# Attention operand stacks: row order, DMA shapes, semaphore counts and the point in the schedule where each stack load is issued

A Trainium2 kernel in raw Bass, reviewed for correctness before it was run.

## The reference

~~~python
import numpy as np
import jax
import jax.numpy as jnp
def _softmax(x, axis=-1):
    return jax.nn.softmax(x, axis=axis)
def _gelu(x):
    return jax.nn.gelu(x, approximate=True)
def _silu(x):
    return jax.nn.silu(x)
def _sigmoid(x):
    return jax.nn.sigmoid(x)
def _layernorm(x, axis=-1, eps=1e-05):
    m = jnp.mean(x, axis=axis, keepdims=True)
    v = jnp.var(x, axis=axis, keepdims=True)
    return (x - m) / jnp.sqrt(v + eps)
def _scatter_add(tgt, idx, src, axis=0):
    return tgt.at[idx].add(src)
def _segment_sum(src, seg, n):
    return jax.ops.segment_sum(src, seg, n)
kernel_name = 'mk_seq_preln_d1_jaxref_r4_bb7288'
def setup_inputs(seed: int=0):
    np.random.seed(seed)
    _w = jnp.asarray
    def _L0_attn_setup():
        import jax, jax.numpy as jnp
        import numpy as np
        import math
        IN_DIM = 256
        LATENT_DIM = 64
        OUT_DIM = 256
        def _kaiming(key, fan_out, fan_in):
            std = math.sqrt(2.0 / fan_in)
            return jax.random.normal(key, (fan_out, fan_in), dtype=jnp.float32) * std
        key = jax.random.key(seed)
        kx, kt, kp, kg = jax.random.split(key, 4)
        x = jax.random.normal(kx, (8, 1024, IN_DIM), dtype=jnp.float32)
        W_theta = _kaiming(kt, LATENT_DIM, IN_DIM)
        W_phi = _kaiming(kp, LATENT_DIM, IN_DIM)
        W_g = _kaiming(kg, OUT_DIM, IN_DIM)
        return {'x': x, 'W_theta': W_theta, 'W_phi': W_phi, 'W_g': W_g}
    _L0_attn_in = _L0_attn_setup()
    def _L0_ffn_setup():
        import jax, jax.numpy as jnp
        import numpy as np
        HID = 256
        NH = 16
        NKV = 4
        HD = HID // NH
        E = 8
        TOPK = 2
        FFN = 512
        EPS = 1e-05
        THETA = 10000.0
        def _rmsnorm(x, w):
            var = jnp.mean(x * x, axis=-1, keepdims=True)
            return x * jax.lax.rsqrt(var + EPS) * w
        def _rope_tables(S):
            inv_freq = 1.0 / THETA ** (jnp.arange(0, HD, 2, dtype=jnp.float32) / HD)
            freqs = jnp.arange(S, dtype=jnp.float32)[:, None] * inv_freq[None, :]
            emb = jnp.concatenate([freqs, freqs], axis=-1)
            return (jnp.cos(emb), jnp.sin(emb))
        def _apply_rope(t, cos, sin):
            t1, t2 = jnp.split(t, 2, axis=-1)
            rot = jnp.concatenate([-t2, t1], axis=-1)
            return t * cos[None, :, None, :] + rot * sin[None, :, None, :]
        key = jax.random.key(seed)
        ks = jax.random.split(key, 6)
        B, S = (1, 512)
        x = jax.random.normal(ks[0], (B, S, HID), dtype=jnp.float32)
        wqkv = jax.random.normal(ks[1], ((NH + 2 * NKV) * HD, HID), dtype=jnp.float32) * 0.02
        wo = jax.random.normal(ks[2], (HID, NH * HD), dtype=jnp.float32) * 0.02
        gate_w = jax.random.normal(ks[3], (E, HID), dtype=jnp.float32) * 0.02
        w13 = jax.random.normal(ks[4], (E, 2 * FFN, HID), dtype=jnp.float32) * 0.02
        w2 = jax.random.normal(ks[5], (E, HID, FFN), dtype=jnp.float32) * 0.02
        return {'x': x, 'ln1_w': jnp.ones((HID,), jnp.float32), 'ln2_w': jnp.ones((HID,), jnp.float32), 'wqkv': wqkv, 'wo': wo, 'gate_w': gate_w, 'w13': w13, 'w2': w2}
    _L0_ffn_in = _L0_ffn_setup()
    _d = {'L0_attn_x': _L0_attn_in['x'], 'L0_attn_W_theta': _L0_attn_in['W_theta'], 'L0_attn_W_phi': _L0_attn_in['W_phi'], 'L0_attn_W_g': _L0_attn_in['W_g'], 'L0_ffn_ln1_w': _L0_ffn_in['ln1_w'], 'L0_ffn_ln2_w': _L0_ffn_in['ln2_w'], 'L0_ffn_wqkv': _L0_ffn_in['wqkv'], 'L0_ffn_wo': _L0_ffn_in['wo'], 'L0_ffn_gate_w': _L0_ffn_in['gate_w'], 'L0_ffn_w13': _L0_ffn_in['w13'], 'L0_ffn_w2': _L0_ffn_in['w2']}
    _x0 = _d['L0_attn_x']
    _d['L0_attn_x'] = jax.random.normal(jax.random.fold_in(jax.random.key(seed), 1), (4, 1024, 256), dtype=_x0.dtype)
    del _x0
    return _d
def reference(L0_attn_x, L0_attn_W_theta, L0_attn_W_phi, L0_attn_W_g, L0_ffn_ln1_w, L0_ffn_ln2_w, L0_ffn_wqkv, L0_ffn_wo, L0_ffn_gate_w, L0_ffn_w13, L0_ffn_w2):
    def _L0_attn_ref(x, W_theta, W_phi, W_g):
        import jax, jax.numpy as jnp
        import numpy as np
        import math
        IN_DIM = 256
        LATENT_DIM = 64
        OUT_DIM = 256
        def _kaiming(key, fan_out, fan_in):
            std = math.sqrt(2.0 / fan_in)
            return jax.random.normal(key, (fan_out, fan_in), dtype=jnp.float32) * std
        theta_x = jnp.einsum('bnf,lf->bnl', x, W_theta)
        phi_x = jnp.einsum('bnf,lf->bnl', x, W_phi)
        fun_g_x = jnp.einsum('bnf,of->bno', x, W_g)
        scale = 1.0 / math.sqrt(IN_DIM)
        att = jnp.einsum('bnl,bml->bnm', theta_x, phi_x) * scale
        return jnp.einsum('bnm,bmo->bno', att, fun_g_x)
    def _L0_ffn_ref(x, ln1_w, ln2_w, wqkv, wo, gate_w, w13, w2):
        import jax, jax.numpy as jnp
        import numpy as np
        HID = 256
        NH = 16
        NKV = 4
        HD = HID // NH
        E = 8
        TOPK = 2
        FFN = 512
        EPS = 1e-05
        THETA = 10000.0
        def _rmsnorm(x, w):
            var = jnp.mean(x * x, axis=-1, keepdims=True)
            return x * jax.lax.rsqrt(var + EPS) * w
        def _rope_tables(S):
            inv_freq = 1.0 / THETA ** (jnp.arange(0, HD, 2, dtype=jnp.float32) / HD)
            freqs = jnp.arange(S, dtype=jnp.float32)[:, None] * inv_freq[None, :]
            emb = jnp.concatenate([freqs, freqs], axis=-1)
            return (jnp.cos(emb), jnp.sin(emb))
        def _apply_rope(t, cos, sin):
            t1, t2 = jnp.split(t, 2, axis=-1)
            rot = jnp.concatenate([-t2, t1], axis=-1)
            return t * cos[None, :, None, :] + rot * sin[None, :, None, :]
        B, S, _ = x.shape
        h = _rmsnorm(x, ln1_w)
        qkv = jnp.einsum('bsh,oh->bso', h, wqkv)
        q = qkv[..., :NH * HD].reshape(B, S, NH, HD)
        k = qkv[..., NH * HD:(NH + NKV) * HD].reshape(B, S, NKV, HD)
        v = qkv[..., (NH + NKV) * HD:].reshape(B, S, NKV, HD)
        cos, sin = _rope_tables(S)
        q = _apply_rope(q, cos, sin)
        k = _apply_rope(k, cos, sin)
        groups = NH // NKV
        k = jnp.repeat(k, groups, axis=2)
        v = jnp.repeat(v, groups, axis=2)
        scale = HD ** (-0.5)
        scores = jnp.einsum('bqhd,bkhd->bhqk', q, k) * scale
        causal = jnp.tril(jnp.ones((S, S), dtype=bool))
        scores = jnp.where(causal[None, None], scores, jnp.finfo(scores.dtype).min)
        probs = jax.nn.softmax(scores, axis=-1)
        attn = jnp.einsum('bhqk,bkhd->bqhd', probs, v).reshape(B, S, NH * HD)
        x = x + jnp.einsum('bso,ho->bsh', attn, wo)
        h = _rmsnorm(x, ln2_w).reshape(-1, HID)
        T = h.shape[0]
        logits = jnp.einsum('th,eh->te', h, gate_w)
        rprobs = jax.nn.softmax(logits.astype(jnp.float32), axis=-1)
        topw, topi = jax.lax.top_k(rprobs, TOPK)
        topw = topw / jnp.sum(topw, axis=-1, keepdims=True)
        wfull = jnp.zeros((T, E), jnp.float32).at[jnp.arange(T)[:, None], topi].set(topw)
        wfull = wfull.astype(h.dtype)
        out = jnp.zeros((T, HID), h.dtype)
        for e in range(E):
            w1 = w13[e, :FFN]
            w3 = w13[e, FFN:]
            g = jax.nn.silu(h @ w1.T) * (h @ w3.T)
            out = out + jnp.einsum('tf,hf->th', g, w2[e]) * wfull[:, e:e + 1]
        return x + out.reshape(B, S, HID)
    x = L0_attn_x
    x = x + _L0_attn_ref(_layernorm(x, axis=-1), L0_attn_W_theta, L0_attn_W_phi, L0_attn_W_g)
    x = x + _L0_ffn_ref(_layernorm(x, axis=-1), L0_ffn_ln1_w, L0_ffn_ln2_w, L0_ffn_wqkv, L0_ffn_wo, L0_ffn_gate_w, L0_ffn_w13, L0_ffn_w2)
    return x
_drawn_inputs = setup_inputs
def setup_inputs(seed=0):
    import zlib
    import numpy as np
    out = dict(_drawn_inputs(seed))
    spreads = {'L0_ffn_ln1_w': (1.0, 0.6), 'L0_ffn_ln2_w': (1.0, 0.6)}
    factors = {'L0_ffn_wqkv': 8.0,
     'L0_ffn_wo': 8.0,
     'L0_ffn_gate_w': 8.0,
     'L0_ffn_w13': 8.0,
     'L0_ffn_w2': 8.0}
    for name, (base, spread) in spreads.items():
        noise = np.random.default_rng([zlib.crc32(name.encode()), seed]).standard_normal(out[name].shape)
        drawn = base * np.exp(spread * noise) if base else spread * noise
        out[name] = jnp.asarray(drawn.astype(out[name].dtype))
    for name, factor in factors.items():
        out[name] = (out[name] * factor).astype(out[name].dtype)
    return out
~~~

## The kernel before

This version passed the check below.

Parts that the change does not touch are left out, as marked.

~~~python
from contextlib import ExitStack
import numpy as np
import concourse.bass as bass
from concourse import mybir
F32 = mybir.dt.float32
BF16 = mybir.dt.bfloat16
I32 = mybir.dt.int32
U32 = mybir.dt.uint32
ALU = mybir.AluOpType
ACT = mybir.ActivationFunctionType
AX = mybir.AxisListType
P = 128
NBATCH, SEQ, D = 4, 1024, 256
KD = D // P
TPB = SEQ // P
NTILE = NBATCH * TPB
LATENT = 64
NH, NKV, HD = 16, 4, 16
GRP = NH // NKV
QK = (NH + NKV) * HD
QKV = (NH + 2 * NKV) * HD
NE, TOPK, FFN = 8, 2, 512
KF = FFN // P
EPS = 1e-5
CH = 512
QR = SEQ // CH
TPR = CH // P
THETA = 10000.0
HK = NKV * HD // 2
KPARTS = (3, 2, 1)
STACK = sum(KPARTS) * HD
NMAX = 2
MASKED = -1e38
NSTACK = 3
GROUPS = ((0, 1, 2), (3,))
RW = D + 2
NOWHERE = 1 << 20
PAD_BLOCKS = 4
NROW = max(len(g) for g in GROUPS) * TPB
NBLK, NYOUT = 7, 4
def n_blocks(batches):
    return (TOPK * len(batches) * SEQ + NE * (P - 1)) // P
NB = [n_blocks(g) for g in GROUPS]
WORK = [(gi, c) for gi in range(len(GROUPS)) for c in range(NB[gi])]
HEAD_GROUPS = [(b, g) for b in range(NBATCH) for g in range(NKV)]
# ... lines 46 to 55 left out
RSQRT_STEPS = 12
# ... lines 57 to 59 left out
def plan():
# ... lines 61 to 178 left out
    def route(gi):
# ... lines 180 to 185 left out
        for s in range(TOPK):
            yield ("weight", gi, s)
            for c in range(len(GROUPS[gi]) * TPB):
                yield ("scatter", gi, s, c)
                yield from pause((6, 1)[gi])
# ... lines 191 to 198 left out
    def fill_rows():
        for gi in range(len(GROUPS)):
            for i in range(-(-NB[gi] // PAD_BLOCKS)):
                yield ("fill", gi, i)
    def sides(b):
        if b:
            yield from closing(b - 1)
        if b + 1 < NBATCH:
            yield from project(b + 1)
        else:
            yield from route(0)
            for x in range(EARLY, NE):
                yield ("w2", x)
    put(("pair",))
    drain(project(0))
    put(("stack", 0, 1))
    drain(max_pass(0, 0, 0))
    late, filling = max_pass(0, 0, 1), fill_rows()
# ... lines 217 to 230 left out
    for n, (b, g) in enumerate(HEAD_GROUPS):
        if g == 0:
            side, side_rate = sides(b), {0: 1.0, NBATCH - 1: 3.0}.get(b, 1.8)
        work = both(b, g) if n else first_group()
        ahead = both_max(*HEAD_GROUPS[n + 1]) if n + 1 < len(HEAD_GROUPS) else iter(())
        ahead_due = side_due = 0.0
        for k, step in enumerate(work):
            if step:
                put(step)
            if n == 0 and (advance(late) or advance(late)):
                continue
            if b == NBATCH - 1 and k % 8 == 0:
                advance(background)
            if k % 20 == 0:
                advance(filling)
            ahead_due += 0.83
            side_due += side_rate
            while ahead_due >= 1:
                advance(ahead)
                ahead_due -= 1
            while side_due >= 1:
                advance(side)
                side_due -= 1
            advance_norms()
            if k == 45 and n + 2 < len(HEAD_GROUPS):
                if g == 2 and b + 1 < NBATCH:
                    drain(side)
                put(("stack", *HEAD_GROUPS[n + 2]))
        drain(ahead)
    while held:
        put(held_pv())
    drain(side)
    drain(background)
    put(("experts",))
    def last_side():
        yield from closing(NBATCH - 1)
        yield from route(1)
    def experts():
        n = len(WORK)
        for w in range(4):
            put(("fetch", w))
        put(("blockT", 0))
        for w in range(n + 1):
            if w < n:
                put(("up", w, 0))
                yield w
            if w >= 1:
                put(("gatedT", w - 1))
            if w + 1 < n:
# ... lines 280 to 290 left out
    for w in experts():
        advance_norms()
        side_due += 1.6
        while side_due >= 1 and w < NB[0] - 6:
            advance(side)
            side_due -= 1
# ... lines 297 to 299 left out
EARLY = (KD * D * 2 + KD * QKV + TPB * D + TPB * NKV * 32 + 2 * CH) // (KF * D)
class Queue:
    def __init__(self, engine, sem):
        self.engine, self.sem, self.passed = engine, sem, {}
    def wait_ge(self, name, n):
        if n > self.passed.get(name, 0):
            self.passed[name] = n
            self.engine.wait_ge(self.sem[name], n)
def slot(name, depth, m, parts=1):
    return f"{name}{m % depth}", 16 * parts * (m // depth + 1)
def mega_kernel(nc, x, wtheta, wphi, wgT, ln1, ln2, wqkvT, woT, gateT, w13T, w2T,
                rope_q, rope_k, eye, tri, ids, out):
    with ExitStack() as ctx:
# ... lines 313 to 317 left out
        def sb(name, shape, dt=F32):
            return ctx.enter_context(nc.sbuf_tensor(name, shape, dt))[:]
# ... lines 320 to 393 left out
        for gi, mem in enumerate((route_a, probs_mem)):
            nt = len(GROUPS[gi]) * TPB
            n8 = nt * NE
            routing.append(carve(mem, [8, 8, n8, n8, n8, n8, n8, 4 * nt, 2 * nt, 8 * NE, NB[gi] + 1]))
        def hot(gi):
            return routing[gi][6].bitcast(BF16)[:, 0:len(GROUPS[gi]) * TPB * NE]
        def places(gi):
            nt = len(GROUPS[gi]) * TPB
            wk, wts = routing[gi][8], routing[gi][7]
            return (wk[:, 0:nt], wk[:, nt:2 * nt]), (wts[:, 0:nt], wts[:, nt:2 * nt])
        bank = [ctx.enter_context(nc.psum_tensor(f"bank{i}", [P, CH], F32))[:] for i in range(8)]
# ... lines 405 to 414 left out
        for step in order:
            if step[0] == "experts":
                banks, taken = [6, 7], 0
            if step[0] not in emptied or step[0] == "gram" and step[2]:
                continue
            i = banks[taken % len(banks)]
            taken += 1
            turn[step] = bank[i], free.get(i)
            free[i] = emptied[step[0]](step)
        recips = nc.dram_tensor("recips", [NBATCH * NKV * QR, GRP, CH], F32, kind="Internal").ap()
        parts = [nc.dram_tensor(f"qk_parts{b}", [3, QK, SEQ], BF16, kind="Internal").ap() for b in range(NBATCH)]
        rows = [nc.dram_tensor(f"routed{i}", [n * P, RW], F32, kind="Internal").ap() for i, n in enumerate(NB)]
        x_v = x.rearrange("b (j p) d -> b p j d", p=P)
        out_t = out.rearrange("b (j p) d -> (b j) p d", p=P)
        out_rows = out.rearrange("b n d -> (b n) d")
        def kview(w):
            return w.rearrange("(k p) n -> p k n", p=P)
        def q_rows(b, qp):
            return parts[b][qp, 0:NH * HD, :].rearrange("(i g h) t -> g i h t", g=NKV, h=GRP)
        names = ["load_eye", "load_latent", "load_wg", "load_wqkv", "load_rope", "load_tri", "load_ids", "load_ln2", "load_wo", "load_gate",
                 "x_half0", "x_half1", "set", "ids2", "first_stack0", "first_stack1", "stack0", "stack1", "stack2",
                 "pair_mm", "xnT_mm", "gram_mm", "square_mm", "x1_mm", "hT_mm", "v_mm", "k_mm", "q1_mm", "q2_mm", "max_mm", "maxT_mm",
                 "score_mm", "pv_mm", "wo_mm", "h2T_mm", "gate_mm", "rank_mm", "blockT_mm", "up_mm", "gatedT_mm", "down_mm",
                 "pair_out", "xnT_out", "gram_out", "square_out", "hT_out", "v_out", "split_hi", "split_mid", "exp", "pv_out", "h2T_out",
                 "weight_exp", "silu", "gatedT_out",
                 "const", "wqkv", "stats", "aggr", "norm1", "xn", "x1", "stats2", "aggr2", "norm2", "h", "rope", "split_sum", "split_res", "split_lo",
                 "max", "mxc", "neg", "recip", "norm", "x2", "stats3", "aggr3", "norm3", "h2", "logits", "route", "rank_out", "weight",
                 "blockT_out", "gated", "y", "mask", "base", "add_out"]
        for name, depth in (("split_store", 4), ("max_load", 2), ("sums_load", 2), ("recips_store", 2), ("spread", 2), ("pack", 2),
                            ("base_store", 4), ("w13_load", 4), ("w2_load", 4), ("block_load", 6), ("pad_store", 2), ("scatter", 6)):
            names += [f"{name}{i}" for i in range(depth)]
        sem = {n: ctx.enter_context(nc.semaphore(n)) for n in names}
        def buffer_loaded(q, b, g, r):
            n = b * NKV + g
            if n == 0:
                for c in range(r + 1):
                    q.wait_ge(f"first_stack{c}", 16 * (len(KPARTS) + sum(KPARTS)))
            else:
                q.wait_ge(f"stack{n % NSTACK}", 16 * 2 * len(KPARTS) * (n // NSTACK + (n % NSTACK > 0)))
        def landed(q, name, depth, n):
            for m in range(max(n - depth, 0), n):
                q.wait_ge(*slot(name, depth, m))
        def split_unit(b, c, u):
            return (b * QR + c) * 3 + u
        def chunk(b, g, r):
            return (b * NKV + g) * QR + r
        def scatters(gi):
            return sum(TOPK * len(g) * TPB for g in GROUPS[:gi + 1])
        def routed(gi, part):
            n = sum(sum(route_steps(i)) for i in range(gi))
            first, second = route_steps(gi)
            return n + {"hot": first, "places": first + 3 + NE + 14, "all": first + second}[part]
        block = ctx.enter_context(nc.Block())
        @block.sync
        def _(e):
            q = Queue(e, sem)
            def load_x(b):
                for i in range(2):
                    half = slice(i * TPB // 2, (i + 1) * TPB // 2)
                    q.wait_ge(f"x_half{i}", 16 * b)
                    if b > 1:
# ... lines 476 to 483 left out
            e.dma_start(ln1_s, ln1.rearrange("(k p) -> p k", p=P), allow_slow_non_contiguous=True).then_inc(sem["load_wqkv"], 16)
            for dst, src in ((cosT, rope_q[0]), (sinT, rope_q[1]), (cosK[0:NKV * HD, :], rope_k[0]), (sinK[0:NKV * HD, :], rope_k[1])):
                e.dma_start(dst, src).then_inc(sem["load_rope"], 16)
            e.dma_start(tri_in.rearrange("p (a b) -> p a b", a=2), tri).then_inc(sem["load_tri"], 16)
# ... lines 488 to 491 left out
            def projected():
                q.wait_ge("square_mm", last["square"])
                q.wait_ge("v_mm", last["v"])
                q.wait_ge("q2_mm", last["q2_mm"])
                q.wait_ge("split_lo", last["k_mm"] * 3)
                q.wait_ge("rope", 7 * last["k_mm"])
                landed(q, "split_store", 4, last["k_mm"] * 3)
            for step in order:
                stage, *at = step
                if stage == "load_x" and at[0]:
                    load_x(at[0])
                elif stage == "split" and at[3] == 4:
                    b, c, u, _ = at
                    m, cols = split_unit(b, c, u), slice(c * CH, (c + 1) * CH)
                    r0, n = ((NH * HD, 2 * HK), (0, P), (P, P))[u]
                    q.wait_ge(*slot("split_store", 4, m - 4))
                    q.wait_ge("split_mid", m + 1)
                    q.wait_ge("split_lo", m + 1)
                    e.dma_start(parts[b][:, r0:r0 + n, cols].rearrange("s r t -> r s t"), splits[m % 2][0:n]).then_inc(sem[f"split_store{m % 4}"], 16)
                elif stage == "first_stack":
                    c, = at
                    cols, to = slice(c * CH, (c + 1) * CH), 0
                    landed(q, "split_store", 4, 3 * (c + 1))
                    for qp, nk in enumerate(KPARTS):
                        e.dma_start(stack[0][to:to + nk * HD, GRP, cols], parts[0][0:nk, NH * HD:QK:NKV, cols]).then_inc(sem[f"first_stack{c}"], 16)
                        for _ in range(nk):
                            e.dma_start(stack[0][to:to + HD, 0:GRP, cols], q_rows(0, qp)[0][:, :, cols]).then_inc(sem[f"first_stack{c}"], 16)
                            to += HD
                elif stage == "stack":
                    b, g = at
                    n, to = b * NKV + g, 0
                    s = stack[n % NSTACK]
                    landed(q, "split_store", 4, 3 * QR * (b + 1))
                    if n >= NSTACK:
                        done = n - NSTACK
                        q.wait_ge("score_mm", nth["score", done // NKV, done % NKV, QR - 1, SEQ // P - 1, GRP - 1])
                        q.wait_ge("max_mm", nth["max", done // NKV, done % NKV, QR - 1, len(max_units(QR - 1)) - 1])
                    for qp, nk in enumerate(KPARTS):
                        rows_to = slice(to, to + nk * HD)
                        to += nk * HD
                        e.dma_start(s[rows_to, 0:GRP, :].rearrange("p h t -> p (h t)"),
                                    q_rows(b, qp)[g].rearrange("i h t -> i (h t)").unsqueeze(0).broadcast_to([nk, HD, GRP * SEQ])
                                    ).then_inc(sem[f"stack{n % NSTACK}"], 16)
                        e.dma_start(s[rows_to, GRP, :], parts[b][0:nk, NH * HD + g:QK:NKV, :]).then_inc(sem[f"stack{n % NSTACK}"], 16)
                elif stage == "maxT":
                    b, g, r = at
                    m, s = chunk(b, g, r), stack[(b * NKV + g) % NSTACK]
                    q.wait_ge(*slot("max_load", 2, m - 2, 8))
                    q.wait_ge("neg", 3 * nth[step])
                    for c in range(NMAX):
                        for hh in range(GRP):
                            e.dma_start(s[STACK + c:STACK + c + 1, hh, r * CH:(r + 1) * CH], mneg_parts[hh * TPR:(hh + 1) * TPR, c, :]
                                        ).then_inc(sem[f"max_load{m % 2}"], 16)
                elif stage == "sums":
                    m = chunk(*at)
                    q.wait_ge("pv_out", m + 1)
                    q.wait_ge(*slot("recips_store", 2, m - 2))
                    e.dma_start(sums[m % 2], heads_out[m % 2][HD:P:32, :]).then_inc(sem[f"sums_load{m % 2}"], 16)
                elif stage == "recip":
                    m = chunk(*at)
                    q.wait_ge("recip", m + 1)
                    e.dma_start(recips[m].rearrange("h (p c) -> (h p) c", c=sums[0].shape[1]), sums[m % 2]).then_inc(sem[f"recips_store{m % 2}"], 16)
                elif stage == "spread":
                    m = chunk(*at)
                    q.wait_ge(*slot("recips_store", 2, m))
                    q.wait_ge("const", 4)
                    q.wait_ge("norm", m)
                    e.dma_start(recip_rows, recips[m].unsqueeze(1).broadcast_to([GRP, 32, CH])).then_inc(sem[f"spread{m % 2}"], 16)
                elif stage == "norm":
                    b, g, r = at
                    m = chunk(b, g, r)
                    k, row = divmod(g * GRP * HD, P)
                    q.wait_ge("norm", m + 1)
                    q.wait_ge(*slot("pack", 2, m - 2, GRP))
                    q.wait_ge("wo_mm", TPB * b)
                    for hh in range(GRP):
                        e.dma_start(attnT[row + hh * HD:row + (hh + 1) * HD, k, r * CH:(r + 1) * CH], heads_out[m % 2][32 * hh:32 * hh + HD, :]
                                    ).then_inc(sem[f"pack{m % 2}"], 16)
                elif stage == "base":
                    b, j = at
                    m = b * TPB + j
                    q.wait_ge(*slot("base_store", 4, m - 4))
                    q.wait_ge("base", m + 1)
                    e.dma_start(out_t[m], x1[b % 2][:, j]).then_inc(sem[f"base_store{m % 4}"], 16)
                elif stage == "fill":
                    gi, i = at
                    m = nth[step] - 1
                    to = rows[gi].rearrange("(n p) c -> p n c", p=P)[:, i * PAD_BLOCKS:min((i + 1) * PAD_BLOCKS, NB[gi])]
                    q.wait_ge(*slot("pad_store", 2, m - 2))
                    q.wait_ge("set", 2)
                    e.dma_start(to, pad.unsqueeze(1).broadcast_to([P, to.shape[1], RW])).then_inc(sem[f"pad_store{m % 2}"], 16)
                elif stage == "w13":
                    k, ex = at
                    m = nth[step] - 1
                    projected()
                    q.wait_ge(*slot("w13_load", 4, m - 4))
                    e.dma_start(w13_s[:, k, ex * 2 * FFN:(ex + 1) * 2 * FFN], w13T[k * P:(k + 1) * P, ex, :]).then_inc(sem[f"w13_load{m % 4}"], 16)
                elif stage == "w2":
                    ex, = at
                    m = nth[step] - 1
                    projected()
                    q.wait_ge(*slot("w2_load", 4, m - 4))
                    landed(q, "base_store", 4, (NBATCH - 1) * TPB)
                    q.wait_ge("pv_mm", nth["pv", NBATCH - 2, NKV - 1, QR - 1, SEQ // P - 1])
                    if ex >= EARLY:
                        q.wait_ge("route", routed(0, "all"))
# ... lines 598 to 603 left out
                elif stage == "fetch":
# ... lines 605 to 607 left out
                    if w >= 6:
                        q.wait_ge(*slot("block_load", 6, w - 6))
                    if w >= NBLK:
                        q.wait_ge("blockT_mm", w - NBLK + 1)
                        q.wait_ge("y", w - NBLK + 1)
                        q.wait_ge("add_out", 16 * (w - NBLK + 1))
                    e.dma_start(blocks[w % NBLK], rows[gi][c * P:(c + 1) * P, :]).then_inc(sem[f"block_load{w % 6}"], 16)
            q.wait_ge("add_out", 16 * len(WORK))
            landed(q, "base_store", 4, NTILE)
        @block.gpsimd
        def _(e):
# ... lines 619 to 631 left out
            for v in v1:
                setting()
                e.memset(v[:, :, :, HD:HD + 1], 1.0).then_inc(sem["set"], 1)
            for s in stack:
                setting()
                e.memset(s[STACK:STACK + NMAX, GRP, :], 1.0).then_inc(sem["set"], 1)
            setting()
            q.wait_ge("load_ids", 16)
# ... lines 640 to 646 left out
            for step in order:
# ... lines 648 to 678 left out
                elif stage == "scatter":
                    gi, s, c = at
                    m = nth[step] - 1
                    t = GROUPS[gi][0] * TPB + c
                    q.wait_ge(*slot("scatter", 6, m - 6))
                    q.wait_ge("weight", nth["weight", gi, s])
                    landed(q, "pad_store", 2, sum(-(-n // PAD_BLOCKS) for n in NB[:gi + 1]))
# ... lines 686 to 688 left out
                elif stage == "down":
# ... lines 690 to 694 left out
                    e.indirect_dma_start(out_rows, bass.IndirectOffsetOnAxis(ap=blocks[w % NBLK].bitcast(I32)[:, D:D + 1], axis=0), youts[w % NYOUT], None,
                                         bounds_check=NBATCH * SEQ - 1, oob_is_err=False, compute_op=ALU.add).then_inc(sem["add_out"], 16)
            q.wait_ge("add_out", 16 * len(WORK))
        @block.scalar
        def _(e):
            q = Queue(e, sem)
            for step in order:
# ... lines 702 to 720 left out
                elif stage == "v":
# ... lines 722 to 724 left out
                    if b > 1:
                        q.wait_ge("pv_mm", nth["pv", b - 2, NKV - 1, QR - 1, SEQ // P - 1])
                    e.activation(v1[b % 2][:, :, :, 0:HD], turn[step][0].rearrange("p (t g c) -> p t g c", t=TPB, g=NKV), ACT.Copy
                                 ).then_inc(sem["v_out"], 1)
                elif stage == "split" and at[3] in (1, 3):
                    b, c, u, i = at
                    m, n = split_unit(b, c, u), (2 * HK, P, P)[u]
                    if i == 1:
                        q.wait_ge("split_sum", m + 1)
                        q.wait_ge(*slot("split_store", 4, m - 2))
                        e.activation(splits[m % 2][0:n, 0], qk32[0:n], ACT.Copy).then_inc(sem["split_hi"], 1)
                    else:
                        q.wait_ge("split_res", m + 1)
                        e.activation(splits[m % 2][0:n, 1], qres[0:n], ACT.Copy).then_inc(sem["split_mid"], 1)
                elif stage == "score":
# ... lines 740 to 742 left out
                    q.wait_ge("pv_mm", m - 1)
                    e.activation(probs[m % 2][:, hh, q0:CH], turn[step][0][:, q0:CH], ACT.Exp, scale=float(HD) ** -0.5).then_inc(sem["exp"], 1)
                elif stage == "pv":
                    b, g, r, kt = at
                    if kt == (r + 1) * TPR - 1:
                        m = chunk(b, g, r)
                        q.wait_ge("pv_mm", nth[step])
                        q.wait_ge(*slot("pack", 2, m - 2, GRP))
                        e.activation(heads_out[m % 2], pv_bank, ACT.Copy).then_inc(sem["pv_out"], 1)
                elif stage == "h2T":
# ... lines 753 to 771 left out
        def _(e):
# ... lines 773 to 827 left out
            def route(gi):
# ... lines 829 to 861 left out
                in_chain(n)
                e.tensor_tensor(e1v, iota_e, q1.unsqueeze(2).broadcast_to([P, nt, NE]), ALU.is_equal).then_inc(sem[n], 1)
                yield
                in_chain(n)
                e.tensor_tensor(e2v, iota_e, q2.unsqueeze(2).broadcast_to([P, nt, NE]), ALU.is_equal).then_inc(sem[n], 1)
                yield
                in_chain(n)
# ... lines 869 to 915 left out
                in_chain(n)
                e.scalar_tensor_tensor(posv, startb.unsqueeze(1).broadcast_to([P, nt, NE]), float(P), posv, ALU.mult, ALU.add).then_inc(sem[n], 1)
                yield
                in_chain(n)
# ... lines 920 to 952 left out
            for step in order:
# ... lines 954 to 981 left out
                elif stage == "x1":
# ... lines 983 to 985 left out
                    q.wait_ge("xn", TPB * (b + 1))
                    e.tensor_tensor(to, grid(turn[step][0], 2), to, ALU.add).then_inc(sem["x1"], 1)
                elif stage == "stats2":
                    b, j = at
# ... lines 990 to 1006 left out
                elif stage == "k_mm":
                    b, c = at
                    cols, n, bk = slice(c * CH, (c + 1) * CH), split_unit(b, c, 0), turn[step][0]
                    lo, hi = slice(0, HK), slice(HK, 2 * HK)
                    q.wait_ge("k_mm", nth[step])
                    q.wait_ge("load_rope", 64)
                    q.wait_ge("split_sum", n)
                    e.tensor_tensor(rot1[0:2 * HK], bk[0:2 * HK, :], cosK[0:2 * HK, cols], ALU.mult).then_inc(sem["rope"], 1)
                    e.tensor_tensor(rot2[lo], bk[hi, :], sinK[lo, cols], ALU.mult).then_inc(sem["rope"], 1)
                    e.tensor_tensor(rot2[hi], bk[lo, :], sinK[hi, cols], ALU.mult).then_inc(sem["rope"], 1)
                elif stage == "q2_mm":
                    b, c = at
                    cols, n = slice(c * CH, (c + 1) * CH), split_unit(b, c, 0)
                    first, second = turn["q1_mm", b, c][0], turn[step][0]
                    q.wait_ge("q1_mm", nth[step])
                    q.wait_ge("q2_mm", nth[step])
                    q.wait_ge("split_sum", n - 1)
                    e.tensor_tensor(rot3, first, cosT[:, cols], ALU.mult).then_inc(sem["rope"], 1)
                    e.tensor_tensor(rot4, second, sinT[:, cols], ALU.mult).then_inc(sem["rope"], 1)
                    q.wait_ge("split_sum", n + 1)
                    e.tensor_tensor(rot1, second, cosT[:, cols], ALU.mult).then_inc(sem["rope"], 1)
                    e.tensor_tensor(rot2, first, sinT[:, cols], ALU.mult).then_inc(sem["rope"], 1)
                elif stage == "split" and at[0] == 0 and at[3] in (0, 4):
                    b, c, u, i = at
                    m, n = split_unit(b, c, u), (2 * HK, P, P)[u]
                    r1, r2 = rots[u == 1]
                    sp3 = splits[m % 2]
                    if i == 0:
                        q.wait_ge("rope", 7 * (b * QR + c) + (3, 5, 7)[u])
                        q.wait_ge("split_res", m)
                        e.tensor_tensor(qk32[0:n], r1[0:n], r2[0:n], (ALU.add, ALU.subtract, ALU.add)[u]).then_inc(sem["split_sum"], 1)
                    else:
                        q.wait_ge("split_mid", m + 1)
                        e.tensor_tensor(sp3[0:n, 2], qres[0:n], sp3[0:n, 1], ALU.subtract).then_inc(sem["split_lo"], 1)
                elif stage == "max":
                    b, g, r, u = at
                    j, k0, w, hs, diag, half = max_units(r)[u]
                    to = mx[:, half, :].rearrange("p (h j) -> p h j", h=GRP)[:, hs[0]:hs[-1] + 1, j % TPR]
                    q.wait_ge("max_mm", nth[step])
                    m = chunk(b, g, r)
                    q.wait_ge("maxT_mm", m if r else m - 1)
                    q.wait_ge("mxc", m // QR)
                    e.tensor_reduce(to, turn[step][0][:, 0:len(hs) * w].rearrange("p (h k) -> p h k", h=len(hs)), AX.X, ALU.max).then_inc(sem["max"], 1)
                elif stage == "maxT":
                    b, g, r = at
                    m, bk = chunk(b, g, r), turn[step][0]
                    if r:
                        q.wait_ge("max", nth["max", b, g, r, len(max_units(r)) - 1])
                        q.wait_ge("maxT_mm", m)
                        e.tensor_tensor(mxc, mx[:, 0], mx[:, 1], ALU.max).then_inc(sem["mxc"], 1)
                    q.wait_ge("maxT_mm", m + 1)
                    e.tensor_scalar(mneg, bk[0:16, 0:P], -1.0, None, ALU.mult).then_inc(sem["neg"], 1)
                    q.wait_ge("neg", 3 * m + 1)
                    if m:
                        q.wait_ge(*slot("max_load", 2, m - 1, 8))
                    e.tensor_copy(mneg_parts[:, 0], mneg).then_inc(sem["neg"], 1)
                    q.wait_ge("neg", 3 * m + 2)
                    e.tensor_tensor(mneg_parts[:, 1], mneg, mneg_parts[:, 0], ALU.subtract).then_inc(sem["neg"], 1)
                elif stage == "recip":
                    m = chunk(*at)
                    q.wait_ge(*slot("sums_load", 2, m))
                    e.reciprocal(sums[m % 2], sums[m % 2]).then_inc(sem["recip"], 1)
                elif stage == "norm":
                    m = chunk(*at)
                    q.wait_ge(*slot("spread", 2, m))
                    e.tensor_tensor(heads_out[m % 2], heads_out[m % 2], recip_rows, ALU.mult).then_inc(sem["norm"], 1)
                elif stage == "wo":
                    b, j = at
                    o, t = b % 2, b * TPB + j
                    hr = hrow[:, t % NROW, 0:D]
                    q.wait_ge("norm2", (2 * RSQRT_STEPS + 4) * (b + 1))
                    q.wait_ge("x2", 2 * t)
                    e.tensor_scalar(yrow, x1[o][:, j], mean1[:, o, j:j + 1], rstd[:, o, j:j + 1], ALU.subtract, ALU.mult).then_inc(sem["x2"], 1)
                    q.wait_ge("wo_mm", nth[step])
                    q.wait_ge("x2", 2 * t + 1)
                    q.wait_ge("set", 10)
                    if t >= NROW:
                        q.wait_ge("ids2", 1)
                        landed(q, "scatter", 6, scatters(0))
# ... lines 1086 to 1109 left out
                elif stage == "rank":
                    gi, = at
                    bk, n8 = turn[step][0], len(GROUPS[gi]) * TPB * NE
                    q.wait_ge("rank_mm", gi + 1)
                    q.wait_ge("route", routed(gi, "hot"))
                    e.tensor_copy(routing[gi][4], bk[:, 0:n8]).then_inc(sem["rank_out"], 1)
                    e.tensor_copy(routing[gi][5], bk[:, n8:2 * n8]).then_inc(sem["rank_out"], 1)
                elif stage == "weight":
                    gi, s = at
                    t0, nt = GROUPS[gi][0] * TPB, len(GROUPS[gi]) * TPB
                    q.wait_ge("route", routed(gi, "places"))
                    if s:
                        landed(q, "scatter", 6, scatters(gi) - nt)
                    e.tensor_copy(hrow[:, t0 % NROW:t0 % NROW + nt, D + 1], places(gi)[1][s]).then_inc(sem["weight"], 1)
                elif stage == "blockT":
# ... lines 1125 to 1127 left out
                    e.tensor_copy(blockT[w % 2], grid(turn[step][0][:, 0:KD * P], KD)).then_inc(sem["blockT_out"], 1)
                elif stage == "up" and at[1]:
                    w, _ = at
                    q.wait_ge("silu", w + 1)
# ... lines 1132 to 1140 left out
        def _(e):
            q = Queue(e, sem)
            offset = {}
            for step in order:
# ... lines 1145 to 1170 left out
                elif stage == "square":
                    b, second = at
                    lhs, rhs = (pairT, gw) if second else (gram, wgT_s)
                    if second:
                        q.wait_ge("square_out", nth[step] - 1)
                        q.wait_ge("pair_out", 1)
                    else:
                        q.wait_ge("gram_out", b + 1)
                        q.wait_ge("load_wg", 16)
# ... lines 1180 to 1199 left out
                elif stage == "v":
# ... lines 1201 to 1203 left out
                    for j in range(TPB):
                        for k in range(KD):
                            m = e.matmul(bk[:, j * NKV * HD:(j + 1) * NKV * HD], hT[:, k, j * P:(j + 1) * P], wqkv_s[:, k, QK:QKV],
                                         start=(k == 0), stop=(k == KD - 1))
                    m.then_inc(sem["v_mm"], 1)
                elif stage in ("k_mm", "q1_mm", "q2_mm"):
                    b, c = at
                    r0, n = {"k_mm": (NH * HD, 2 * HK), "q1_mm": (0, P), "q2_mm": (P, P)}[stage]
                    q.wait_ge("hT_out", TPB // 2 * (b + 1))
                    q.wait_ge("wqkv", KD)
                    for k in range(KD):
                        m = e.matmul(bk[0:n, :], wqkv_s[:, k, r0:r0 + n], hT[:, k, c * CH:(c + 1) * CH], start=(k == 0), stop=(k == KD - 1))
                    m.then_inc(sem[stage], 1)
                elif stage == "max":
                    b, g, r, u = at
                    j, k0, w, hs, diag, _ = max_units(r)[u]
                    s = stack[(b * NKV + g) % NSTACK]
                    buffer_loaded(q, b, g, r)
                    q.wait_ge("const", 4)
                    for c, hh in enumerate(hs):
                        m = e.matmul(bk[:, c * w:(c + 1) * w], s[0:STACK, hh, j * P:(j + 1) * P], s[0:STACK, GRP, k0:k0 + w], start=True, stop=not diag)
                        if diag:
                            m = e.matmul(bk[:, (c + 1) * w - P:(c + 1) * w], identb, causal, start=False, stop=True)
                    m.then_inc(sem["max_mm"], 1)
                elif stage == "maxT":
                    b, g, r = at
                    if r:
                        q.wait_ge("mxc", b * NKV + g + 1)
                    else:
                        q.wait_ge("max", nth["max", b, g, r, len(max_units(r)) - 1])
                    e.transpose(bk[0:16, 0:P], mxc if r else mx[:, 0], ident).then_inc(sem["maxT_mm"], 1)
                elif stage == "score":
                    b, g, r, kt, hh = at
                    q0, s = max(kt * P - r * CH, 0), stack[(b * NKV + g) % NSTACK]
                    q.wait_ge(*slot("max_load", 2, chunk(b, g, r), 8))
                    q.wait_ge("set", 9)
                    e.matmul(bk[:, q0:CH], s[0:STACK + NMAX, GRP, kt * P:(kt + 1) * P], s[0:STACK + NMAX, hh, r * CH + q0:(r + 1) * CH],
                             start=True, stop=True).then_inc(sem["score_mm"], 1)
                elif stage == "pv":
                    b, g, r, kt = at
                    q0, nk, pb = max(kt * P - r * CH, 0), (r + 1) * TPR, probs[(nth[step] - 1) % 2]
                    q.wait_ge("exp", nth["score", b, g, r, kt, GRP - 1])
                    if kt >= r * TPR:
                        q.wait_ge("mask", nth["mask", b, g, r, kt])
                    q.wait_ge("v_out", b + 1)
                    if kt == 0:
                        q.wait_ge("pv_out", chunk(b, g, r))
                    for hh in range(GRP):
                        m = e.matmul(pv_bank[32 * hh:32 * hh + 32, q0:CH], v1[b % 2][:, kt, g, :], pb[:, hh, q0:CH], start=(kt == 0), stop=(kt == nk - 1))
                    m.then_inc(sem["pv_mm"], 1)
                elif stage == "wo":
                    b, j = at
                    for m in (NKV * QR * (b + 1) - 2, NKV * QR * (b + 1) - 1):
                        q.wait_ge(*slot("pack", 2, m, GRP))
                    q.wait_ge("load_wo", 16)
                    for k in range(KD):
                        m = e.matmul(bk[:, 0:D], attnT[:, k, j * P:(j + 1) * P], wo_s[:, k], start=(k == 0), stop=(k == KD - 1))
                    m.then_inc(sem["wo_mm"], 1)
                elif stage == "h2T":
# ... lines 1263 to 1274 left out
                elif stage == "rank":
                    gi, = at
                    n8 = len(GROUPS[gi]) * TPB * NE
                    q.wait_ge("route", routed(gi, "hot"))
                    q.wait_ge("const", 4)
# ... lines 1280 to 1291 left out
                elif stage == "blockT":
                    w, = at
                    q.wait_ge(*slot("block_load", 6, w))
                    for k in range(KD):
                        m = e.transpose(bk[:, k * P:(k + 1) * P], blocks[w % NBLK][:, k * P:(k + 1) * P], ident)
# ... lines 1297 to 1336 left out
def kernel(L0_attn_x, L0_attn_W_theta, L0_attn_W_phi, L0_attn_W_g, L0_ffn_ln1_w, L0_ffn_ln2_w,
# ... lines 1338 to 1357 left out
    args = [nc.dram_tensor(k, v.shape, mybir.dt.from_np(v.dtype), kind="ExternalInput").ap() for k, v in ins.items()]
    out = nc.dram_tensor("out_0", [NBATCH, SEQ, D], F32, kind="ExternalOutput").ap()
# ... lines 1360 to 1363 left out
~~~

## The change

The change reorders the rows of the stacked q/k operands so that the head dimension is outermost and the split part innermost. Each load then has a leading dimension of 16, and those that led with nk = 2 or 3 before can spread over more DMA engines. The first group's q loads become one DMA per query head, covering all repeats of a part. The load of the stack two groups ahead moves from step 45 to step 6 wherever its batch is already projected, so that it lands well before the max pass needs it.

~~~diff
--- before.py
+++ after.py
@@ -251,9 +251,9 @@
             while side_due >= 1:
                 advance(side)
                 side_due -= 1
             advance_norms()
-            if k == 45 and n + 2 < len(HEAD_GROUPS):
+            if k == (45 if g == 2 else 6) and n + 2 < len(HEAD_GROUPS):
                 if g == 2 and b + 1 < NBATCH:
                     drain(side)
                 put(("stack", *HEAD_GROUPS[n + 2]))
         drain(ahead)
@@ -447,9 +447,9 @@
         def buffer_loaded(q, b, g, r):
             n = b * NKV + g
             if n == 0:
                 for c in range(r + 1):
-                    q.wait_ge(f"first_stack{c}", 16 * (len(KPARTS) + sum(KPARTS)))
+                    q.wait_ge(f"first_stack{c}", 16 * len(KPARTS) * (1 + GRP))
             else:
                 q.wait_ge(f"stack{n % NSTACK}", 16 * 2 * len(KPARTS) * (n // NSTACK + (n % NSTACK > 0)))
         def landed(q, name, depth, n):
             for m in range(max(n - depth, 0), n):
@@ -512,12 +512,15 @@
                     c, = at
                     cols, to = slice(c * CH, (c + 1) * CH), 0
                     landed(q, "split_store", 4, 3 * (c + 1))
                     for qp, nk in enumerate(KPARTS):
-                        e.dma_start(stack[0][to:to + nk * HD, GRP, cols], parts[0][0:nk, NH * HD:QK:NKV, cols]).then_inc(sem[f"first_stack{c}"], 16)
-                        for _ in range(nk):
-                            e.dma_start(stack[0][to:to + HD, 0:GRP, cols], q_rows(0, qp)[0][:, :, cols]).then_inc(sem[f"first_stack{c}"], 16)
-                            to += HD
+                        rows_to = slice(to, to + nk * HD)
+                        to += nk * HD
+                        e.dma_start(stack[0][rows_to, GRP, cols], parts[0][0:nk, NH * HD:QK:NKV, cols].rearrange("s i t -> i s t")
+                                    ).then_inc(sem[f"first_stack{c}"], 16)
+                        for hh in range(GRP):
+                            e.dma_start(stack[0][rows_to, hh, cols], q_rows(0, qp)[0][:, hh, cols].unsqueeze(1).broadcast_to([HD, nk, CH])
+                                        ).then_inc(sem[f"first_stack{c}"], 16)
                 elif stage == "stack":
                     b, g = at
                     n, to = b * NKV + g, 0
                     s = stack[n % NSTACK]
@@ -528,16 +531,17 @@
                         q.wait_ge("max_mm", nth["max", done // NKV, done % NKV, QR - 1, len(max_units(QR - 1)) - 1])
                     for qp, nk in enumerate(KPARTS):
                         rows_to = slice(to, to + nk * HD)
                         to += nk * HD
+                        e.dma_start(s[rows_to, GRP, :], parts[b][0:nk, NH * HD + g:QK:NKV, :].rearrange("s i t -> i s t")
+                                    ).then_inc(sem[f"stack{n % NSTACK}"], 16)
                         e.dma_start(s[rows_to, 0:GRP, :].rearrange("p h t -> p (h t)"),
-                                    q_rows(b, qp)[g].rearrange("i h t -> i (h t)").unsqueeze(0).broadcast_to([nk, HD, GRP * SEQ])
+                                    q_rows(b, qp)[g].rearrange("i h t -> i (h t)").unsqueeze(1).broadcast_to([HD, nk, GRP * SEQ])
                                     ).then_inc(sem[f"stack{n % NSTACK}"], 16)
-                        e.dma_start(s[rows_to, GRP, :], parts[b][0:nk, NH * HD + g:QK:NKV, :]).then_inc(sem[f"stack{n % NSTACK}"], 16)
                 elif stage == "maxT":
                     b, g, r = at
                     m, s = chunk(b, g, r), stack[(b * NKV + g) % NSTACK]
-                    q.wait_ge(*slot("max_load", 2, m - 2, 8))
+                    q.wait_ge(*slot("max_load", 2, m - 2, NMAX * GRP))
                     q.wait_ge("neg", 3 * nth[step])
                     for c in range(NMAX):
                         for hh in range(GRP):
                             e.dma_start(s[STACK + c:STACK + c + 1, hh, r * CH:(r + 1) * CH], mneg_parts[hh * TPR:(hh + 1) * TPR, c, :]
@@ -1057,9 +1061,9 @@
                     q.wait_ge("maxT_mm", m + 1)
                     e.tensor_scalar(mneg, bk[0:16, 0:P], -1.0, None, ALU.mult).then_inc(sem["neg"], 1)
                     q.wait_ge("neg", 3 * m + 1)
                     if m:
-                        q.wait_ge(*slot("max_load", 2, m - 1, 8))
+                        q.wait_ge(*slot("max_load", 2, m - 1, NMAX * GRP))
                     e.tensor_copy(mneg_parts[:, 0], mneg).then_inc(sem["neg"], 1)
                     q.wait_ge("neg", 3 * m + 2)
                     e.tensor_tensor(mneg_parts[:, 1], mneg, mneg_parts[:, 0], ALU.subtract).then_inc(sem["neg"], 1)
                 elif stage == "recip":
@@ -1234,9 +1238,9 @@
                     e.transpose(bk[0:16, 0:P], mxc if r else mx[:, 0], ident).then_inc(sem["maxT_mm"], 1)
                 elif stage == "score":
                     b, g, r, kt, hh = at
                     q0, s = max(kt * P - r * CH, 0), stack[(b * NKV + g) % NSTACK]
-                    q.wait_ge(*slot("max_load", 2, chunk(b, g, r), 8))
+                    q.wait_ge(*slot("max_load", 2, chunk(b, g, r), NMAX * GRP))
                     q.wait_ge("set", 9)
                     e.matmul(bk[:, q0:CH], s[0:STACK + NMAX, GRP, kt * P:(kt + 1) * P], s[0:STACK + NMAX, hh, r * CH + q0:(r + 1) * CH],
                              start=True, stop=True).then_inc(sem["score_mm"], 1)
                 elif stage == "pv":
~~~

## The check

The check is the build for the chip, then a run in the instruction-level simulator with its race detector on. The run must end, and the outputs must be finite and agree with the reference within bounds. The ways it can end:

A. it passes
B. a data race: two accesses to the same memory (SBUF, PSUM or DRAM) that nothing orders, a PSUM bank conflict among them
C. a semaphore race: a wait that different increments can meet, or an increment or clear that is not ordered with a wait and can change what the wait sees
D. deadlock or hang: instructions wait on each other for ever, whether the build finds the cycle, the simulator stops, or the run times out
E. NaN or inf turns up in an output or on the way
F. wrong values: finite, but they differ from the reference by more than the check allows
G. a read of memory that was never written or still holds another tile's data, or an access out of bounds
H. the build refuses the kernel: no space, an operand or instruction that the hardware rules do not allow, or a check of the builder such as low-precision accumulation
I. the chip stops the program with an error

## The review, before the run

**Row layout (safe).** Source q is now `unsqueeze(1).broadcast_to([HD, nk, ...])`, so row `to + i*nk + s` holds q part qp, dim i. The k load uses `rearrange("s i t -> i s t")`, so the same row holds k part s, dim i. Both sides are permuted alike, and the contraction over STACK = 96 rows does not depend on row order. The mneg rows and ones rows at STACK and above are untouched.

**Shapes (safe).** Destinations are `[nk*HD, CH]`, `[nk*HD, SEQ]` or `[nk*HD, GRP*SEQ]`; sources are 3-D with equal element counts and a contiguous last dim. The old code paired the same kind of destination with `[nk, HD, ...]`. `NH*HD+g:QK:NKV` gives 16 rows for every g.

**Semaphore counts (safe).**
- `first_stack{c}` gets 1 + GRP = 5 DMAs for each of 3 parts, which is 240. `buffer_loaded` waits `16 * len(KPARTS) * (1 + GRP)` = 240.
- `stack{i}` still gets 6 DMAs per load, 96, against multiples of 96.
- `NMAX * GRP` is 8, so the max_load waits are unchanged.

**Buffer reuse with the earlier load (safe).** The load for n+2 overwrites the buffer of group n-1. It waits on that group's last `score_mm` and last `max_mm`. Group n-1's maxes were drained in iteration n-2, and its scores should be placed in iteration n-1, so both precede step 6 of iteration n. For g == 3 the next batch was drained at step 45 of g == 2, so `landed(q, "split_store", ...)` can be met.

**Whether each stack load is issued at all (least trust).** The issue test is now `k == (45 if g == 2 else 6)`. It sits at the bottom of a loop body that has this above it:

`if n == 0 and (advance(late) or advance(late)): continue`

For n = 0, `late` is `max_pass(0, 0, 1)`. The definition of `advance` is not shown. The `or` makes sense if it returns the step it placed, with the second call skipping a pause. While `late` still yields steps, the rest of the body is then skipped.

The length of `late` can be bounded. Chunk r = 1 has four row tiles j = 4..7 and four heads.
- The first half of the keys costs 16 × 512 = 8192 bank columns.
- The diagonal half costs 4 × (128 + 256 + 384 + 512) = 5120 columns.
- A unit holds at most 512 columns, so there are at least 26 max steps plus a maxT.

At one placed step per trip, the first trips, k = 6 among them, all take the `continue`. Step 45 lay beyond that, which is why the old version worked. Step 6 does not. The equality holds once per k, so it is never retried. Group 0 has g = 0, so `("stack", 0, 2)` is never put in the order. The earlier `put(("stack", 0, 1))` covers only n = 1.

**Consequence.** In iteration 1, `ahead` is `both_max(0, 2)`. TensorE runs `buffer_loaded(q, 0, 2, 0)`, which waits for `stack2` ≥ 16·2·3·(0 + 1) = 96. The only other early producer of `stack2` is the load for n = 5. That load sits later in the sync queue and itself waits for group 2's last score and max. TensorE would run those only after the wait it is stuck on. `stack2` stays at 0, TensorE stops, and VectorE, ScalarE and sync stop behind it. No uninitialised stack is read, because the wait stands before the matmul.

**What could rescue it.** `advance` could return something falsy after placing a step, or `first_group` could drain `late` before step 6. A truthy return only on exhaustion is excluded: it would also have skipped step 45 in the version that passed. An always-falsy return would make the `continue` dead code.

**Numerics.** Only the fp32 accumulation order over the 96 rows changes, which is negligible.

Chances: A 8%, B 2%, C 1%, D 84%, E 1%, F 1%, G 1%, H 2%, I 0%.

Forecast: D.

## The result

The version deadlocked.

~~~text
DeadlockException: Deadlock detected!
simulate(): machine quiescent with 60 timeline(s) still parked — deadlock:
  core 0 I-1642: parked on SemWait { wait: SyncWait { sync_type: semaphore, id: 149, ant_name: Some("exp"), wait_mode: sem_ge_imm, wait_value: Some(52), wait_reg: None }, receive_overhead_ns: 35 }
  core 0 I-1644: parked on DeviceAcquire { device: Engine { engine: Pool, component: WAIT_STAGE }, role: OTHER, parts: DeviceParts { mask: 65535, mode: 0 } }
  core 0 I-1646: parked on DeviceAcquire { device: Engine { engine: Pool, component: WAIT_STAGE }, role: OTHER, parts: DeviceParts { mask: 65535, mode: 0 } }
  core 0 I-1648: parked on DeviceAcquire { device: Engine { engine: Pool, component: WAIT_STAGE }, role: OTHER, parts: DeviceParts { mask: 65535, mode: 0 } }
  core 0 I-1650: parked on DeviceAcquire { device: Engine { engine: Pool, component: WAIT_STAGE }, role: OTHER, parts: DeviceParts { mask: 65535, mode: 0 } }
  core 0 I-1652: parked on DeviceAcquire { device: Engine { engine: Pool, component: WAIT_STAGE }, role: OTHER, parts: DeviceParts { mask: 65535, mode: 0 } }
  core 0 I-1654: parked on DeviceAcquire { device: Engine { engine: Pool, component: WAIT_STAGE }, role: OTHER, parts: DeviceParts { mask: 65535, mode: 0 } }
  core 0 I-1656: parked on DeviceAcquire { device: Engine { engine: Pool, component: WAIT_STAGE }, role: OTHER, parts: DeviceParts { mask: 65535, mode: 0 } }
  core 0 I-1658: parked on DeviceAcquire { device: Engine { engine: Pool, component: WAIT_STAGE }, role: OTHER, parts: DeviceParts { mask: 65535, mode: 0 } }
  core 0 I-191: parked on SemWait { wait: SyncWait { sync_type: semaphore, id: 150, ant_name: Some("pv_out"), wait_mode: sem_ge_imm, wait_value: Some(2), wait_reg: None }, receive_overhead_ns: 0 }
  core 0 I-2926: parked on SemWait { wait: SyncWait { sync_type: semaphore, id: 121, ant_name: Some("gram_mm"), wait_mode: sem_ge_imm, wait_value: Some(4), wait_reg: None }, receive_overhead_ns: 8 }
  core 0 I-2928: parked on DeviceAcquire { device: Engine { engine: Activation, component: WAIT_STAGE }, role: OTHER, parts: DeviceParts { mask: 65535, mode: 0 } }
  core 0 I-2930: parked on DeviceAcquire { device: Engine { engine: Activation, component: WAIT_STAGE }, role: OTHER, parts: DeviceParts { mask: 65535, mode: 0 } }
  core 0 I-2932: parked on DeviceAcquire { device: Engine { engine: Activation, component: WAIT_STAGE }, role: OTHER, parts: DeviceParts { mask: 65535, mode: 0 } }
[cut]
~~~

## The repair

A later version passed the same check. Against the failing version:

~~~diff
--- before.py
+++ after.py
@@ -231,37 +231,37 @@
     for n, (b, g) in enumerate(HEAD_GROUPS):
         if g == 0:
             side, side_rate = sides(b), {0: 1.0, NBATCH - 1: 3.0}.get(b, 1.8)
         work = both(b, g) if n else first_group()
         ahead = both_max(*HEAD_GROUPS[n + 1]) if n + 1 < len(HEAD_GROUPS) else iter(())
         ahead_due = side_due = 0.0
         for k, step in enumerate(work):
             if step:
                 put(step)
+            if k == (45 if g == 2 else 6) and n + 2 < len(HEAD_GROUPS):
+                if g == 2 and b + 1 < NBATCH:
+                    drain(side)
+                put(("stack", *HEAD_GROUPS[n + 2]))
             if n == 0 and (advance(late) or advance(late)):
                 continue
             if b == NBATCH - 1 and k % 8 == 0:
                 advance(background)
             if k % 20 == 0:
                 advance(filling)
             ahead_due += 0.83
             side_due += side_rate
             while ahead_due >= 1:
                 advance(ahead)
                 ahead_due -= 1
             while side_due >= 1:
                 advance(side)
                 side_due -= 1
             advance_norms()
-            if k == (45 if g == 2 else 6) and n + 2 < len(HEAD_GROUPS):
-                if g == 2 and b + 1 < NBATCH:
-                    drain(side)
-                put(("stack", *HEAD_GROUPS[n + 2]))
         drain(ahead)
     while held:
         put(held_pv())
     drain(side)
     drain(background)
     put(("experts",))
     def last_side():
         yield from closing(NBATCH - 1)
         yield from route(1)
~~~

## Which parts matter

Each of these was run through the same check:

- only the part of the repair at lines 240 to 240 (from `if n == 0 and (advance(late) or advance(late)):`) of the failing version: failed with a data race ("RaceCondition: Single-core race (core 0) / WRITE(stack_mem) without proper synchronization with prior op WRITE(stack_mem) that updates stack0 to 16, but this WRITE only waited on stack0 >= 0. Both are SDMA packets (numbered per (queue, engine) ring, over the whole run, in the order their producers registered them): prior is packets on HWDGE queue of SP (qSPDynamicHW) engines 0,1,2,3,4,5,6,7,8,9,10,11,12,13,14,15 (#111 on engine 0); current is packets on HWDGE queue of SP (qSPDynamicHW) engines 0,1,2,3,4,5,6,7,8,9,10,11,12,13,14,15 (#117 on engine 0): sam")
- only the part of the repair at lines 255 to 258 (from `if k == (45 if g == 2 else 6) and n + 2 < len(HEAD_GROUPS):`) of the failing version: deadlocked, as before

## Why

**The fault.** The new test `if k == (45 if g == 2 else 6) and n + 2 < len(HEAD_GROUPS):` stands at the bottom of the loop body. Above it is `if n == 0 and (advance(late) or advance(late)): continue`. While `late` still hands out steps in iteration n = 0, nothing below the `continue` runs. The test is an equality, true on one trip only. At k = 6 that trip is skipped, so `put(("stack", *HEAD_GROUPS[n + 2]))` never runs for n = 0, and `("stack", 0, 2)` is missing from `order`.

In the passing version the same block fired at k = 45. By then `late`, which is `max_pass(0, 0, 1)`, no longer caused the `continue`.

**Who waits for whom.**
- TensorE: iteration 1 takes `both_max(0, 2)` as `ahead`. Its max steps call `buffer_loaded(q, 0, 2, ...)`, which waits for `stack2` ≥ 16 · 2 · 3 · (0 + 1) = 96.
- Sync: the first load left in `order` that increments `stack2` is the one for n = 5, put in iteration 3. It also waits for group 2's last `score_mm` and `max_mm`, and TensorE issues those after the wait in question.

So no increment can arrive. TensorE halts, and the other engines halt one by one behind it.

**The message.** One group makes 4 · 4 + 8 · 4 = 48 score steps, each adding 1 to `exp`. The value 52 is therefore the fourth head of group 1's first key block. The Pool wait fits the mask of that block, whose lines are left out. TensorE thus stopped before group 1's first four scores were through, which is early in iteration 1.

`pv_out` ≥ 2 fits sync's `sums` step for chunk 1, `q.wait_ge("pv_out", m + 1)`. TensorE has the same value for chunk 2, but behind an `exp` wait of 52 that was not met. `gram_mm` ≥ 4 on ScalarE waits for a TensorE product as well. The message is cut before any line that names `stack2`, so that wait is inferred from the code.

**The repair.** It moves the block above the `continue`, directly after `put(step)`. The trip k = 6 of iteration 0 then always reaches it, and the load is issued. At that point nothing holds the load back for long: `project(0)` was drained before, and n = 2 is below `NSTACK`, so no buffer is being reused. This is a cure, because the missing producer now exists.

**The runs of the parts.**
- Removal alone (lines 255 to 258) still deadlocks. No trip of the loop then puts a stack load at all.
- Insertion alone (line 240) no longer reports a deadlock but a write-write race on `stack_mem`, the earlier write raising `stack0` to 16 and the later one six packets behind it on the same ring, which is the length of one load. Both copies of the block fire in iterations after the first, so a stack is loaded twice. HEAD_GROUPS[3], put in iteration 1, is the first load that counts on `stack0`.

The insertion supplies the load that was missing. The removal is needed only so that the other loads are not issued twice.

**What has nothing to do with it.** The repair keeps the row reorder, the `broadcast_to([HD, nk, ...])` sources, the split of the first stack by head, the count `16 * len(KPARTS) * (1 + GRP)` and the `NMAX * GRP` waits. The later version passed with them.

**Not settled.** `advance` and `max_pass` are left out, so the exact trip on which `late` stops causing the `continue` is unknown; trip 6 was still skipped, and the passing version reached the block at trip 45. Whether the insertion-only version would have deadlocked later is hidden by the race. Keeping 45 for n = 0 only should also work (not run).

## On a chip

Yes: the order lacks the load, so TensorE's semaphore wait can never be met on silicon either, and the run would end as a hang and an execution timeout. This rests on the code and on the Trainium skill's page "Debugging Trainium Hangs", which names unsatisfiable semaphore waits as a cause of hangs.

## The review in hindsight

The review found the fault and forecast the right letter. The deciding step was to read the new trip number together with the control flow above it: "The equality holds once per k, so it is never retried." It had bounded `late` with numbers, at least 26 units of at most 512 bank columns, which puts k = 6 inside the skipped stretch and is consistent with step 45 lying beyond it.

It also used the passing version as evidence about the hidden `advance`: a truthy return only on exhaustion would have skipped step 45 too. It followed the missing load to the wait of 96 on `stack2` and showed that the next producer, n = 5, cannot help. The tool's values agree: `exp` stuck below 52 places the stop early in iteration 1.

No flaw bears on the outcome. "Group n-1's maxes were drained in iteration n-2" does not cover n = 1, where group 0's maxes come from the pass before the loop and from `late`. The statement that group n-1's scores "should be placed in iteration n-1" was not traced, but the repaired run passed with the earlier load.

## What to carry to other kernels

When the trip on which a one-time action fires is changed, read every `continue` above it in the loop body: an equality test that is skipped on its single trip is lost for good. Then list the producers of each semaphore in the order in which they are issued, and check that the first wait has one placed before it. When such an action is moved, remove the old copy, since the run with both copies loaded a stack twice and raced.
